# A change to a kernel

A Trainium2 kernel in raw Bass. Each change is traced through the code before it is run; then its result is given, and at the end why.

## The kernel

This version passes the check below. Parts that the changes do not touch are left out, as marked.

~~~python
import concourse.bass as bass
from concourse import mybir
from contextlib import ExitStack
import math
def lm_tower_kernel(
    nc: bass.Bass,
    tok_ids: bass.AP,
    var_ids: bass.AP,
    tok_table: bass.AP,
    fam_onehot: bass.AP,
    var_cols: bass.AP,
    var_int: bass.AP,
# ... lines 13 to 37 left out
):
# ... lines 39 to 42 left out
    P = 128
    BATCH, S = var_ids.shape
    JB = S // P
    NV, NF = fam_onehot.shape
    NG = 32
    IN, H = W1.shape
    D = W2.shape[1]
# ... lines 50 to 55 stand in the diff
    VW = NF + 4
    SEL = NF + NG
    CW = 2 + 2 * NF + 2 * NG
    GROUPS = N // 2
    TG = 3
    TILES = GROUPS * TG
    WR, AR, ER = 4, 6, 6
    BY_ACT = (2,5)
    ACC = JB * (1 + N - 2 * len(BY_ACT))
    LO, HI = 0.0001, 10.0
    MID, HALF = (HI + LO) / 2.0, (HI - LO) / 2.0
# ... lines 67 to 71 left out
    with ctx:
        def sb(name, shape, dt=f32):
            return ctx.enter_context(nc.sbuf_tensor(name, shape, dt))
        def sem(name):
            return ctx.enter_context(nc.semaphore(name))
        ident = sb("ident", [P, P])
        ident_bf = sb("ident_bf", [P, P], bf16)
        bidiag = sb("bidiag", [P, P + 1])
        before = sb("before", [P, P])
        ones = sb("ones", [P, P])
        shift = sb("shift", [P, P])
        edge = sb("edge", [P, P])
        avg = sb("avg", [P, P])
        avg_edge = sb("avg_edge", [P, P])
# ... lines 86 to 89 left out
        tok_sb = sb("tok_sb", [P, BATCH * JB], i32)
# ... lines 91 to 97 left out
        w1g = sb("w1g", [IN, H])
        b1_sb = sb("b1_sb", [H, 1])
        bias1 = sb("bias1", [H, 1])
        w2_sb = sb("w2_sb", [H + 1, D])
        scale_sb = sb("scale_sb", [H + 1, 1])
        abias_lo = sb("abias_lo", [P, N])
# ... lines 104 to 114 stand in the diff
        wq1_lo = sb("wq1_lo", [P, FF], bf16)
        wq1_hi = sb("wq1_hi", [DH, FF], bf16)
        w2raw = sb("w2raw", [P, FC, D])
        aw2_row = sb("aw2_row", [P, D])
        raw2_row = sb("raw2_row", [P, D])
        wq2 = sb("wq2", [P, FC, D], bf16)
# ... lines 121 to 126 left out
        aw1_col = sb("aw1_col", [P, FC])
        up_scale = sb("up_scale", [P, FC])
        up_bias = sb("up_bias", [P, FC])
        down_scale = sb("down_scale", [P, D])
        down_bias = sb("down_bias", [P, D])
        idx = sb("idx", [P, JB], i32)
        vid_b = sb("vid_b", [NV, S], i32)
        onehot = sb("onehot", [NV, S])
        feat = sb("feat", [P, JB, IN])
# ... lines 136 to 147 left out
        xhatT = sb("xhatT", [IN, S])
        hidT = sb("hidT", [H + 1, S])
        h0 = sb("h0", [P, JB, D])
        stat2 = sb("stat2", [P, JB, 6])
        mv2 = sb("mv2", [P, JB, 2])
        rstd2 = sb("rstd2", [P, JB])
# ... lines 154 to 160 stand in the diff
        soft = sb("soft", [P, JB, D])
        delta = sb("delta", [P, JB, D])
        junk = sb("junk", [P, JB, D])
        sumsq = sb("sumsq", [P, JB])
        rrms = sb("rrms", [P, JB])
        lnd = sb("lnd", [P, JB, 2 * P])
        root = sb("root", [P, JB, D])
# ... lines 168 to 170 left out
        lndT_lo = sb("lndT_lo", [P, S])
        lndT_hi = sb("lndT_hi", [P, S])
# ... lines 173 to 187 left out
        xqT = sb("xqT", [P, 2, S], bf16)
        up = sb("up", [P, FC, S])
        hq = sb("hq", [P, FC, S], bf16)
        h1b = sb("h1b", [P, JB, D])
        y = sb("y", [P, JB, D])
        v_ps = ctx.enter_context(nc.psum_tensor("v_ps", [P, 2, 512], f32))
# ... lines 194 to 199 stand in the diff
        k_ffn_step = sem("k_ffn_step")
        k_pool = sem("k_pool")
# ... lines 202 to 206 left out
        a_ready = sem("a_ready")
# ... lines 208 to 214 left out
        idx_done = sem("idx_done")
        gathered = sem("gathered")
# ... lines 217 to 219 left out
        mask_done = sem("mask_done")
# ... lines 221 to 225 left out
        xhat_done = sem("xhat_done")
# ... lines 227 to 231 left out
        h0_done = sem("h0_done")
        stat2_done = sem("stat2_done")
        rstd2_done = sem("rstd2_done")
        xn_done = sem("xn_done")
        xT_mm = sem("xT_mm")
# ... lines 237 to 242 stand in the diff
        sumsq_done = sem("sumsq_done")
        clamp_done = sem("clamp_done")
        bcur_done = sem("bcur_done")
        rrms_done = sem("rrms_done")
        delta_done = sem("delta_done")
        lnd_done = sem("lnd_done")
        root_done = sem("root_done")
        lndT_mm = sem("lndT_mm")
        lndT_done = sem("lndT_done")
        xin_mm = sem("xin_mm")
        xin_done = sem("xin_done")
        s_done = sem("s_done")
        skip_done = sem("skip_done")
        c_done = sem("c_done")
# ... lines 257 to 262 left out
        up_done = sem("up_done")
# ... lines 264 to 270 left out
        def after(eng, semaphore, value):
            if not isinstance(value, int) or value > 0:
                eng.wait_ge(semaphore, value)
        def let_pass(eng):
            eng.sem_inc(passed, 1)
        def passes(eng, body):
            body(-2, head=True, front=False, main=False, back=False)
            body(-1, head=True, front=True, main=False, back=False)
            body(0, head=True, front=True, main=True, back=False)
            body(1, head=True, front=True, main=True, back=True)
            with eng.Fori(2, BATCH - 2) as b:
                body(b, head=True, front=True, main=True, back=True)
            body(BATCH - 2, head=False, front=True, main=True, back=True)
            body(BATCH - 1, head=False, front=False, main=True, back=True)
# ... lines 285 to 294 stand in the diff
        @block.sync
# ... lines 296 to 302 stand in the diff
            const(gamma_sb[:, :], ln_gamma)
# ... lines 304 to 326 stand in the diff
                if head:
                    after(sp, onehot_done, b + 2)
                    sp.dma_start(vid_b[:, :], var_ids[bass.ds(b + 2, 1), :].broadcast_to([NV, S])).then_inc(vid_in, 16)
                if isinstance(b, int) and b == -2:
# ... lines 331 to 339 left out
            def store(row):
                sp.wait_ge(y_done, row + 1)
# ... lines 342 to 345 left out
            sp.wait_ge(stored, 16 * BATCH)
        @block.gpsimd
        def _(pool):
            made = [0]
            def const(ins):
                made[0] += 1
                ins.then_inc(k_pool, 1)
            def select_where(tile, width, base, fill, op=ALU.not_equal, step=-1, mult=1):
# ... lines 354 to 361 stand in the diff
            select_where(bidiag[:, :], P + 1, 0, 1.0)
            select_where(bidiag[:, :], P + 1, 1, 1.0)
            select_where(before[:, :], P, 0, 1.0, op=ALU.is_ge)
            select_where(shift[:, :], P, 1, 1.0)
            select_where(edge[:, :], P, -(P - 1), 1.0)
            select_where(avg[:, :], P, 0, 0.25)
# ... lines 368 to 371 left out
            const(pool.iota(col_id[:, :], pattern=[[1, NG]], base=0, channel_multiplier=0,
                            allow_small_or_imprecise_dtypes=True))
            assert made[0] == POOL_CONSTS
            pool.iota(feat[:, :, VW + NT], pattern=[[P, JB]], base=0, channel_multiplier=1,
                      allow_small_or_imprecise_dtypes=True).then_inc(k_pool, 1)
            pool.memset(minus_half[:, :], -0.5).then_inc(k_pool, 1)
# ... lines 378 to 384 stand in the diff
                let_pass(pool)
                pool.tensor_scalar(dst, var, scale, eps, ALU.mult, ALU.add).then_inc(done, 1)
                pool.wait_ge(done, value - 1)
                pool.tensor_tensor(dst, dst, minus_half[:, :], ALU.pow).then_inc(done, 1)
# ... lines 389 to 395 stand in the diff
                    pool.wait_ge(bcur_done, b + 1)
                    pool.wait_ge(s_done, b + 1)
                after(pool, v_ready, TILES * b + TG * (g - WR + 1))
# ... lines 399 to 407 left out
            def add_products(b, g):
# ... lines 409 to 412 left out
                for nn in range(2):
                    after(pool, prod_added, 2 * before_it + nn)
                    pool.tensor_tensor(acc[:, :, :], acc[:, :, :], prod[:, nn, :, :], ALU.add).then_inc(prod_added, 1)
            def body(b, head, front, main, back):
# ... lines 417 to 432 stand in the diff
                        power(rstd3[:, :], mv3[:, :, 1], LN_EPS, 1.0, rstd3_done, 3 * b - 1)
                        pool.wait_ge(rstd3_done, 3 * b - 1)
                        let_pass(pool)
                        pool.tensor_scalar(rstd3[:, :], rstd3[:, :], inv_a1[:, 0:1], None, ALU.mult).then_inc(rstd3_done, 1)
                    if back and k == 5:
                        after(pool, y_done, b - 1)
                        pool.tensor_tensor(h1b[:, :, :], h1[:, :, :],
                                           down_bias[:, :].unsqueeze(1).broadcast_to([P, JB, D]), ALU.add).then_inc(h1b_done, 1)
# ... lines 441 to 446 left out
                    if front and k == 12:
                        after(pool, acc_step, ACC * b + JB)
                        pool.wait_ge(xn_done, b + 2)
                        pool.tensor_tensor(skip0[:, :, :], xn[:, :, :],
                                           d_row[:, :].unsqueeze(1).broadcast_to([P, JB, D]), ALU.mult).then_inc(skip_done, 1)
# ... lines 452 to 461 left out
                    if back and k == 23:
                        pool.wait_ge(scaled, b)
                        after(pool, stored, 16 * (b - 1))
                        after(pool, h1b_done, b)
                        pool.tensor_tensor(y[:, :, :], xq_raw[:, :, :], h1b[:, :, :], ALU.add).then_inc(y_done, 1)
# ... lines 467 to 472 stand in the diff
            def make_abar(b, k):
                g, r = divmod(k, TG)
                tile = TILES * b + k
                after(act, scan_done, tile - AR + 1)
                if k == 0:
                    act.wait_ge(lndT_done, b + 1)
                src, bias = (lndT_lo, abias_lo[:, 2 * g + r:2 * g + r + 1]) if r < 2 else (lndT_hi, abias_hi[:, g:g + 1])
                nc.scalar.activation(abar[:, k % AR, :], src[:, :], ACT.Tanh, bias=bias, scale=-0.5).then_inc(a_ready, 1)
            def products(b, g):
                before_it = len(BY_ACT) * b + BY_ACT.index(g)
                act.wait_ge(c_done, 4 * b + 3)
                after(act, prod_added, 2 * before_it)
                for half in range(2):
                    act.wait_ge(eT_ready, 2 * (GROUPS * b + g) + half + 1)
                    for j in (2 * half, 2 * half + 1):
                        for nn in range(2):
# ... lines 489 to 495 stand in the diff
                        make_abar(b, ahead)
                    if front and ahead >= TILES:
                        make_abar(b + 1, ahead - TILES)
                    if main and k % TG == 1 and k // TG - 1 in BY_ACT:
                        products(b, k // TG - 1)
                    if front and k == 0:
                        act.wait_ge(xT_mm, b + 2)
                        nc.scalar.copy(xT_lo[:, :], side[:, 0, :])
# ... lines 504 to 521 stand in the diff
                        nc.scalar.activation(flat, flat, ACT.Ln, bias=1.0).then_inc(soft_log, 1)
                        nc.scalar.preload_act_table_set("gelu_and_others")
                    if head and k == 5:
                        act.wait_ge(var_mm, b + 3)
                        after(act, xhat_done, b + 2)
                        ps = side[:, 0, 0:JB * (VW + SEL)].rearrange("p (j f) -> p j f", j=JB)
                        nc.scalar.copy(feat[:, :, NT:NT + VW], ps[:, :, 0:VW])
                        nc.scalar.copy(select[:, :, :], ps[:, :, VW:VW + SEL]).then_inc(var_done, 1)
                    if front and k == 7:
                        act.wait_ge(soft_done, b + 2)
                        for j in range(JB):
                            last = nc.scalar.activation(junk[:, j, :], soft[:, j, :], ACT.Square, accum_out=sumsq[:, j:j + 1])
                        last.then_inc(sumsq_done, 1)
                    if back and k == 6:
                        act.wait_ge(xqT_mm, b)
                        nc.scalar.copy(xqT[:, 0, :], side_bf[:, 1, 0:S])
                        nc.scalar.copy(xqT[0:DH, 1, :], side_bf[0:DH, 1, S:2 * S]).then_inc(xqT_done, 1)
                    if back and k in UP_SLOT:
                        c, bank = UP_SLOT[k]
                        act.wait_ge(up_mm, FC * (b - 1) + c + 1)
                        if c == 0:
                            after(act, hq_done, 4 * (b - 1))
                        nc.scalar.activation(up[:, c, :], side[:, bank, :], ACT.Gelu, bias=up_bias[:, c:c + 1],
                                             scale=up_scale[:, c:c + 1]).then_inc(up_done, 1)
                    if back and k in (13, 17):
                        half = 0 if k == 13 else 1
# ... lines 548 to 571 stand in the diff
                    if head and k == 15:
                        act.wait_ge(hid_mm, b + 3)
                        nc.scalar.activation(hidT[0:H, :], side[0:H, 0, :], ACT.Gelu, bias=bias1[:, 0:1]).then_inc(hid_done, 1)
                    if head and k == 17:
                        act.wait_ge(h0_mm, b + 3)
# ... lines 577 to 587 stand in the diff
            dve.wait_ge(k_pool, POOL_ALL)
            dve.wait_ge(k_load, 16 * CONST_LOADS)
            nc.vector.tensor_copy(vintf[:, :], vint[:, :]).then_inc(k_step, 1)
# ... lines 591 to 602 left out
            nc.vector.tensor_tensor(bias1[:, :], side[0:H, 0, 0:1], b1_sb[:, :], ALU.add).then_inc(k_made, 1)
            dve.wait_ge(k_made, 1)
            def scan(b, k):
                tile = TILES * b + k
                dve.wait_ge(v_ready, tile + 1)
                dve.wait_ge(a_ready, tile + 1)
# ... lines 609 to 630 left out
            def statistics(src, stat, mv, done, value):
                for j in range(JB):
                    last = nc.vector.bn_stats(stat[:, j, :], src[:, j, :])
                last.then_inc(done, 1)
                dve.wait_ge(done, value - 1)
                let_pass(dve)
                for j in range(JB):
                    last = nc.vector.bn_aggr(mv[:, j, :], stat[:, j, :])
                last.then_inc(done, 1)
            def prepare_ffn(part):
                def link(ins):
                    prepared[0] += 1
                    ins.then_inc(k_ffn_step, 1)
                    dve.wait_ge(k_ffn_step, prepared[0])
                if part == 0:
                    dve.wait_ge(k_ffn_load, 16 * FFN_LOADS)
                    link(nc.vector.reciprocal(raw2_row[:, :], aw2_row[:, :]))
                    link(nc.vector.reduce_sum(a1[:, :], aa1_row[:, :], axis=AXX))
                    link(nc.vector.reduce_sum(a2[:, :], aa2_row[:, :], axis=AXX))
                    link(nc.vector.tensor_scalar(a1[:, :], a1[:, :], 1.0 / D, None, ALU.mult))
                    link(nc.vector.tensor_scalar(a2[:, :], a2[:, :], 1.0 / FF, None, ALU.mult))
                    link(nc.vector.reciprocal(inv_a1[:, :], a1[:, :]))
                    link(nc.vector.reciprocal(inv_a2[:, :], a2[:, :]))
                    link(nc.vector.tensor_scalar(cap[:, :], inv_a2[:, :], 10.0, QP, ALU.mult, ALU.min))
                    link(nc.vector.tensor_scalar(up_scale[:, :], aw1_col[:, :], a1[:, 0:1], None, ALU.mult))
                    link(nc.vector.tensor_scalar(down_scale[:, :], aw2_row[:, :], a2[:, 0:1], None, ALU.mult))
                if part == 1:
                    link(nc.vector.reciprocal(aw1_row[:, :], aw1_row[:, :]))
                if part in (2, 3, 4):
                    raw, inv, quant = (
                        (wraw_lo[:, :], aw1_row[:, :], wq1_lo[:, :]),
                        (wraw_hi[:, :], aw1_row[0:DH, :], wq1_hi[:, :]),
                        (w2raw[:, :, :], raw2_row[:, :].unsqueeze(1).broadcast_to([P, FC, D]), wq2[:, :, :]))[part - 2]
                    link(nc.vector.tensor_tensor(raw, raw, inv, ALU.mult))
                    link(nc.vector.tensor_scalar(raw, raw, QP, QN, ALU.min, ALU.max))
                    nc.vector.tensor_scalar(quant, raw, MAGIC, MAGIC, ALU.add, ALU.subtract).then_inc(k_ffn, 1)
            prepared = [0]
            def body(b, head, front, main, back):
                for k in range(TILES):
                    if main:
                        scan(b, k)
                        if k >= TG and k % TG == 2:
# ... lines 673 to 682 stand in the diff
                    if head and k == 0:
                        dve.wait_ge(vid_in, 16 * (b + 3))
                        nc.vector.tensor_scalar(onehot[:, :], vid_b[:, :], row_id[:, 0:1], None, ALU.is_equal).then_inc(onehot_done, 1)
# ... lines 686 to 688 left out
                    if main and k == 3:
                        after(dve, acc_step, ACC * b)
                        dve.wait_ge(c_done, 4 * b + 2)
                        nc.vector.tensor_copy(c_cur[:, :, :], c_next[:, :, :]).then_inc(c_done, 1)
                        nc.vector.reduce_sum(kappa[:, :], cb[:, :, :], axis=AXX).then_inc(c_done, 1)
                        dve.wait_ge(c_done, 4 * b + 4)
# ... lines 695 to 698 left out
                    if front and k == 6:
                        dve.wait_ge(soft_log, 3 * (b + 2))
                        nc.vector.scalar_tensor_tensor(soft[:, :, :], z[:, :, :], 0.0, soft[:, :, :], ALU.max,
                                                       ALU.add).then_inc(soft_done, 1)
                    if back and k == 5:
                        dve.wait_ge(rstd3_done, 3 * b)
                        after(dve, y_done, b - 1)
                        for j in range(JB):
                            last = nc.vector.tensor_scalar(xq_raw[:, j, :], h1[:, j, :], mv3[:, j, 0:1], rstd3[:, j:j + 1],
                                                           ALU.subtract, ALU.mult)
                        last.then_inc(xq_done, 1)
# ... lines 710 to 713 left out
                    if head and k == 7:
                        dve.wait_ge(idx_done, b + 3)
                        nc.vector.tensor_scalar(special[:, :], idx[:, :], 3.0, None, ALU.is_ge).then_inc(mask_done, 1)
                        dve.wait_ge(mask_done, 3 * (b + 2) + 1)
                        dve.wait_ge(gathered, 16 * JB * (b + 3))
                        after(dve, cum_mm, b + 2)
                        nc.vector.scalar_tensor_tensor(run[:, :, 0], feat[:, :, 0], 0.0, special[:, :],
                                                       ALU.is_gt, ALU.mult).then_inc(mask_done, 1)
                        dve.wait_ge(mask_done, 3 * (b + 2) + 2)
                        nc.vector.tensor_tensor(run[:, :, 1], feat[:, :, 1], run[:, :, 0], ALU.mult).then_inc(mask_done, 1)
# ... lines 724 to 793 left out
                    if head and k == 22:
                        dve.wait_ge(rstd2_done, 2 * (b + 3))
                        for j in range(JB):
                            last = nc.vector.tensor_scalar(xn[:, j, :], h0[:, j, :], mv2[:, j, 0:1], rstd2[:, j:j + 1],
                                                           ALU.subtract, ALU.mult)
                        last.then_inc(xn_done, 1)
            passes(dve, body)
        @block.tensor
        def _(pe):
            pe.wait_ge(k_pool, POOL_ALL)
            pe.wait_ge(k_load, 16 * CONST_LOADS)
            nc.tensor.matmul(side[0:H, 0, 0:1], w1_sb[:, :], beta_sb[:, :], start=True, stop=True).then_inc(k_bias, 1)
            pe.wait_ge(k_made, 1)
            def weigh(b, k):
# ... lines 808 to 812 left out
                for j in range(JB):
                    cols = P + 1 if j < JB - 1 else P
                    last = nc.tensor.matmul(v_ps[:, k % 2, j * P:j * P + cols], w[:, g % WR, j, r, :], bidiag[:, 0:cols],
                                            start=(j == 0), stop=(j == JB - 1), skip_group_check=True)
                last.then_inc(v_ready, 1)
            def turn(b, g):
                for half in range(2):
                    if g - 1 in BY_ACT:
                        pe.wait_ge(prod_ready, 2 * (len(BY_ACT) * b + BY_ACT.index(g - 1)) + half + 1)
                    else:
                        after(pe, acc_step, ACC * b + (steps_before(g) if g else 0) - JB * (1 - half))
                    if half == 0:
                        pe.wait_ge(scan_done, TILES * b + TG * (g + 1))
                    for r in range(TG):
                        for j in (2 * half, 2 * half + 1):
                            dst = (e_ps[:, j, r * D:r * D + P] if r < 2
                                   else e_ps[:, j, 0:2 * D].rearrange("p (a d) -> p a d", a=2)[:, :, P:D])
                            last = nc.tensor.transpose(dst, e[:, (TG * g + r) % ER, j * P:(j + 1) * P], ident[:, :])
                    last.then_inc(eT_ready, 1)
            def up_matmul(b, c, bank):
# ... lines 833 to 839 stand in the diff
                    if back and k == 0:
                        turn(b - 1, GROUPS - 1)
                    if k not in (1, 4, 7, 10, 13, 16, 19, 22) and main and k + 2 < TILES:
                        weigh(b, k + 2)
                    if k not in (1, 4, 7, 10, 13, 16, 19, 22) and front and k + 2 >= TILES:
                        weigh(b + 1, k + 2 - TILES)
                    if front and k == 0:
                        pe.wait_ge(xn_done, b + 2)
                        after(pe, lndT_done, b + 1)
                        after(pe, scaled, b - 1)
                        for j in range(JB):
                            nc.tensor.transpose(side[:, 0, j * P:(j + 1) * P], xn[:, j, 0:P], ident[:, :])
                        for j in range(JB):
                            last = nc.tensor.transpose(side[0:DH, 1, j * P:(j + 1) * P], xn[:, j, P:D], ident[:, :])
# ... lines 854 to 870 stand in the diff
                        pe.wait_ge(onehot_done, b + 3)
                        if front:
                            pe.wait_ge(soft_log, 3 * (b + 1) + 1)
                        for j in range(JB):
                            last = nc.tensor.matmul(side[:, 0, j * (VW + SEL):(j + 1) * (VW + SEL)],
                                                    onehot[:, j * P:(j + 1) * P], var_table[:, :], start=True, stop=True)
                        last.then_inc(var_mm, 1)
                    if back and k == 6:
                        pe.wait_ge(xq_done, 3 * b)
                        pe.wait_ge(k_ffn, 3)
                        if front:
                            pe.wait_ge(soft_log, 3 * (b + 1) + 1)
                        else:
                            pe.wait_ge(lndT_done, BATCH)
# ... lines 885 to 887 left out
                        for j in range(JB):
                            last = nc.tensor.transpose(side_bf[0:DH, 1, S + j * P:S + (j + 1) * P], xq[:, j, P:D], ident_bf[:, :])
                        last.then_inc(xqT_mm, 1)
# ... lines 891 to 906 left out
                    if front and k == 10:
                        if head:
                            pe.wait_ge(cum_done, 3 * (b + 3))
                        if back:
                            pe.wait_ge(up_done, FC * (b - 1) + 2)
                        for a in range(2):
                            nc.tensor.matmul(side[:, a, 0:2 * D], avg[:, :], xn[:, 2 * a:2 * a + 2, :], start=True, stop=False,
                                             skip_group_check=True)
                        nc.tensor.matmul(side[:, 0, D:2 * D], avg_edge[:, :], xn[:, 0, :], start=False, stop=True,
# ... lines 916 to 921 stand in the diff
                        pe.wait_ge(up_done, FC * (b - 1) + 2)
                        up_matmul(b, *UP_SLOT[k])
                    if head and k == 14:
                        pe.wait_ge(xhat_done, b + 3)
# ... lines 926 to 932 stand in the diff
                        last.then_inc(xhatT_mm, 1)
                    if head and k == 15:
                        pe.wait_ge(xhatT_done, b + 3)
                        let_pass(pe)
                        nc.tensor.matmul(side[0:H, 0, :], w1g[:, :], xhatT[:, :], start=True, stop=True).then_inc(hid_mm, 1)
                    if back and k in (14, 16):
                        pe.wait_ge(up_done, FC * (b - 1) + (4 if k == 14 else 5))
                        up_matmul(b, *UP_SLOT[k])
                    if head and k == 17:
                        pe.wait_ge(hid_done, b + 3)
                        if back:
                            pe.wait_ge(up_done, FC * b)
                        for j in range(JB):
# ... lines 946 to 962 stand in the diff
                            pe.wait_ge(lndT_done, b + 2)
                        for j in range(JB):
                            for c in range(FC):
                                last = nc.tensor.matmul(side[:, j // 2, (j % 2) * D:(j % 2 + 1) * D], hq[:, c, j * P:(j + 1) * P],
                                                        wq2[:, c, :], start=(c == 0), stop=(c == FC - 1))
                        last.then_inc(down_mm, 1)
# ... lines 969 to 974 left out
def kernel(**inputs):
# ... lines 976 to 987 left out
    arrays = dict(
        tok_ids=lanes(_np.asarray(inputs["x"])), var_ids=_np.asarray(inputs["itok_BS_0_511"]),
        tok_table=_np.stack([t["token_" + n] for n in ("has_int", "log_norm", "signed_norm", "is_zero", "is_one", "is_pow2")], 1),
# ... lines 991 to 994 left out
        tok_scale=t["scale"].reshape(1, 1),
        A_log_lo=A_log[:128], A_log_hi=_np.concatenate([A_log[128:, 0::2], A_log[128:, 1::2]], 0),
        D_param=row(a["D_param"]), W_bc=a["W_bc"], W_dt=a["W_dt"], W_dtp=a["W_dtp"], b_dt=row(a["b_dt"]),
        rms_scale=row(a["rms_scale"]),
# ... lines 999 to 1010 left out
~~~

## The check

Each version is built for the chip and then run in the instruction-level simulator with its race detector on. The run must end, and the outputs must be finite and agree with the reference within bounds. A version can fail by a data race, a semaphore race, a deadlock, NaN or inf, wrong values, a read of memory that it has not written, or a refusal by the build. The simulator fills memory that was never written with NaN and refuses most reads of bytes that still belong to an earlier tile. The race detector takes semaphore waits and drains, with what follows from them, as order. Queue order serves between TensorE's matmuls and transposes, except in the row-tile case below; on another engine it does not order a compute instruction's write after an earlier compute instruction's read, whatever the distance. It also counts as data races, when nothing orders them, two engines on one PSUM bank and 32-partition quadrant, reads included; two matmuls from different row tiles of one tiling mode into one bank and quadrant; and two Pool instructions in which different Q7 cores both read or both write the same 16 partitions, the cores being counted from each operand's start partition. A wait on an engine's compute instruction covers its earlier compute instructions. Most reads of SBUF or PSUM bytes last written under another tensor's name are refused, padding included.

## Change 1, to the kernel above

~~~diff
--- before.py
+++ after.py
@@ -50,6 +50,7 @@
     DH = D - P
     N = A_log_lo.shape[1]
     R = W_dt.shape[1]
+    XR = -(-(2 * N + R) // 32) * 32
     FF = ffn_w1T.shape[1]
     FC = FF // P
     NT = 6
@@ -104,11 +105,9 @@
         abias_hi = sb("abias_hi", [P, N // 2])
         d_row = sb("d_row", [P, D])
         rms_row = sb("rms_row", [P, D])
-        wbc_lo = sb("wbc_lo", [P, 2 * N])
-        wbc_hi = sb("wbc_hi", [DH, 2 * N])
-        wdt_lo = sb("wdt_lo", [P, R])
-        wdt_hi = sb("wdt_hi", [DH, R])
-        wdtp = sb("wdtp", [H + 1, D])
+        wx_lo = sb("wx_lo", [P, XR])
+        wx_hi = sb("wx_hi", [DH, XR])
+        wdtp = sb("wdtp", [XR + 1, D])
         wraw_lo = sb("wraw_lo", [P, FF])
         wraw_hi = sb("wraw_hi", [DH, FF])
         aw1_row = sb("aw1_row", [P, FF])
@@ -154,7 +153,7 @@
         xn = sb("xn", [P, JB, D])
         xT_lo = sb("xT_lo", [P, S])
         xT_hi = sb("xT_hi", [DH, S])
-        dtT = sb("dtT", [H + 1, S])
+        bcdtT = sb("bcdtT", [XR + 1, S])
         bc = sb("bc", [P, JB, 2 * N])
         b_cur = sb("b_cur", [P, JB, N])
         z = sb("z", [P, JB, D])
@@ -194,6 +193,7 @@
         e_ps = ctx.enter_context(nc.psum_tensor("e_ps", [P, JB, 512], f32))
         side = ctx.enter_context(nc.psum_tensor("side", [P, 2, 512], f32))
         side_bf = side[:, :, :].bitcast(bf16)
+        k_tok = sem("k_tok")
         k_load = sem("k_load")
         k_step = sem("k_step")
         passed = sem("passed")
@@ -237,6 +237,7 @@
         xT_done = sem("xT_done")
         dtbc_mm = sem("dtbc_mm")
         dtbc_done = sem("dtbc_done")
+        bc_done = sem("bc_done")
         pre_mm = sem("pre_mm")
         soft_log = sem("soft_log")
         soft_done = sem("soft_done")
@@ -285,10 +286,11 @@
             body(BATCH, head=False, front=False, main=False, back=True)
         def steps_before(g):
             return JB * (1 + 2 * (g - sum(o < g for o in BY_ACT)))
-        CONST_LOADS = 24
+        CONST_LOADS = 23
         FFN_LOADS = 7
-        PREPARE = [2, 8, 14, 15, 21]
-        POOL_CONSTS = 23
+        PREPARE = {(-2, 8): 0, (-2, 16): 1, (-1, 2): 2, (-1, 3): 3, (-1, 4): 4}
+        POOL_ZEROS = 3
+        POOL_CONSTS = 24
         POOL_ALL = POOL_CONSTS + 4
         UP_SLOT = {8: (0, 1), 9: (1, 1), 12: (2, 0), 13: (3, 1), 14: (4, 1), 16: (5, 1)}
         block = ctx.enter_context(nc.Block())
@@ -296,7 +298,7 @@
         def _(sp):
             def const(dst, src):
                 sp.dma_start(dst, src).then_inc(k_load, 16)
-            const(tok_sb[:, :], tok_ids)
+            sp.dma_start(tok_sb[:, :], tok_ids).then_inc(k_tok, 16)
             const(var_table[:, 0:NF], fam_onehot)
             const(var_table[:, NF:VW], var_cols)
             const(vint[:, :], var_int)
@@ -304,23 +306,11 @@
             const(beta_sb[:, :], ln_beta)
             const(w1_sb[:, :], W1)
             const(b1_sb[:, :], b1)
-            const(w2_sb[0:H, :], W2)
-            const(w2_sb[H:H + 1, :], b2)
-            const(scale_sb[:, :], tok_scale[0:1, :].broadcast_to([H + 1, 1]))
-            const(abias_lo[:, :], A_log_lo)
-            const(abias_hi[:, :], A_log_hi)
-            const(d_row[:, :], D_param[0:1, :].broadcast_to([P, D]))
-            const(rms_row[:, :], rms_scale[0:1, :].broadcast_to([P, D]))
-            const(wbc_lo[:, :], W_bc[0:P, :])
-            const(wbc_hi[:, :], W_bc[P:D, :])
-            const(wdt_lo[:, :], W_dt[0:P, :])
-            const(wdt_hi[:, :], W_dt[P:D, :])
-            sp.wait_ge(k_pool, POOL_CONSTS)
-            const(wdtp[0:R, :], W_dtp)
-            const(wdtp[H:H + 1, :], b_dt)
-            const(aw1_col[:, :], alpha_w1_col)
-            const(up_bias[:, :], ffn_b1)
-            const(down_bias[:, :], ffn_b2[0:1, :].broadcast_to([P, D]))
+            sp.wait_ge(k_pool, POOL_ZEROS)
+            const(wx_lo[:, 0:2 * N], W_bc[0:P, :])
+            const(wx_hi[:, 0:2 * N], W_bc[P:D, :])
+            const(wdtp[2 * N:2 * N + R, :], W_dtp)
+            const(wdtp[XR:XR + 1, :], b_dt)
             def ffn_const(dst, src):
                 sp.dma_start(dst, src).then_inc(k_ffn_load, 16)
             def body(b, head, front, main, back):
@@ -354,8 +344,23 @@
                 pool.wait_ge(k_pool, made[0])
                 const(pool.affine_select(out=tile, in_=tile, compare_op=op, fill=fill, base=base,
                                          pattern=[[step, width]], channel_multiplier=mult))
+            def gather(b):
+                after(pool, mask_done, 3 * (b + 2))
+                pool.tensor_copy(idx[:, :], tok_sb[:, bass.ds((b + 2) * JB, JB)]).then_inc(idx_done, 1)
+                after(pool, xhat_done, b + 2)
+                pool.wait_ge(idx_done, b + 3)
+                let_pass(pool)
+                for j in range(JB):
+                    pool.indirect_dma_start(
+                        out=feat[:, j, 0:NT], out_offset=None, in_=tok_table,
+                        in_offset=bass.IndirectOffsetOnAxis(ap=idx[:, j:j + 1], axis=0)).then_inc(gathered, 16)
+            for tile in (wx_lo, wx_hi, wdtp):
+                const(pool.memset(tile[:, :], 0.0))
+            assert made[0] == POOL_ZEROS
+            pool.wait_ge(k_tok, 16)
+            gather(-2)
             for tile, value in ((ident, 0.0), (ident_bf, 0.0), (bidiag, 0.0), (before, 0.0), (ones, 1.0),
-                                (shift, 0.0), (edge, 0.0), (avg, 0.0), (avg_edge, 0.0), (wdtp, 0.0), (dtT, 0.0)):
+                                (shift, 0.0), (edge, 0.0), (avg, 0.0), (avg_edge, 0.0)):
                 const(pool.memset(tile[:, :], value))
             select_where(ident[:, :], P, 0, 1.0)
             select_where(ident_bf[:, :], P, 0, 1.0)
@@ -378,7 +383,7 @@
             pool.wait_ge(k_pool, POOL_CONSTS + 2)
             pool.memset(hidT[H:H + 1, :], 1.0).then_inc(k_pool, 1)
             pool.wait_ge(k_pool, POOL_CONSTS + 3)
-            pool.memset(dtT[H:H + 1, :], 1.0).then_inc(k_pool, 1)
+            pool.memset(bcdtT[XR:XR + 1, :], 1.0).then_inc(k_pool, 1)
             pool.wait_ge(k_pool, POOL_ALL)
             pool.wait_ge(k_load, 16 * CONST_LOADS)
             def power(dst, var, eps, scale, done, value):
@@ -389,7 +394,7 @@
             def build_w(b, g):
                 slot = g % WR
                 if g == 0:
-                    pool.wait_ge(dtbc_done, b + 1)
+                    pool.wait_ge(bc_done, b + 1)
                     after(pool, w_ready, GROUPS * b)
                     let_pass(pool)
                     pool.tensor_copy(b_cur[:, :, :], bc[:, :, 0:N]).then_inc(bcur_done, 1)
@@ -417,16 +422,8 @@
                 for k in range(TILES):
                     if main and k % TG == 2 and k < TILES - 2 * TG:
                         build_w(b, k // TG + 2)
-                    if head and k == 0:
-                        after(pool, mask_done, 3 * (b + 2))
-                        pool.tensor_copy(idx[:, :], tok_sb[:, bass.ds((b + 2) * JB, JB)]).then_inc(idx_done, 1)
-                        after(pool, xhat_done, b + 2)
-                        pool.wait_ge(idx_done, b + 3)
-                        let_pass(pool)
-                        for j in range(JB):
-                            pool.indirect_dma_start(
-                                out=feat[:, j, 0:NT], out_offset=None, in_=tok_table,
-                                in_offset=bass.IndirectOffsetOnAxis(ap=idx[:, j:j + 1], axis=0)).then_inc(gathered, 16)
+                    if head and k == 0 and not (isinstance(b, int) and b == -2):
+                        gather(b)
                     if back and k == 4:
                         pool.wait_ge(k_ffn, 3)
                         pool.wait_ge(stat3_done, 2 * b)
@@ -467,6 +464,21 @@
             passes(pool, body)
         @block.scalar
         def _(act):
+            def const(dst, src):
+                act.dma_start(dst, src).then_inc(k_load, 16)
+            const(w2_sb[0:H, :], W2)
+            const(w2_sb[H:H + 1, :], b2)
+            const(scale_sb[:, :], tok_scale[0:1, :].broadcast_to([H + 1, 1]))
+            const(abias_lo[:, :], A_log_lo)
+            const(abias_hi[:, :], A_log_hi)
+            const(d_row[:, :], D_param[0:1, :].broadcast_to([P, D]))
+            const(rms_row[:, :], rms_scale[0:1, :].broadcast_to([P, D]))
+            const(aw1_col[:, :], alpha_w1_col)
+            const(up_bias[:, :], ffn_b1)
+            const(down_bias[:, :], ffn_b2[0:1, :].broadcast_to([P, D]))
+            act.wait_ge(k_pool, POOL_ZEROS)
+            const(wx_lo[:, 2 * N:2 * N + R], W_dt[0:P, :])
+            const(wx_hi[:, 2 * N:2 * N + R], W_dt[P:D, :])
             act.wait_ge(k_pool, POOL_ALL)
             act.wait_ge(k_load, 16 * CONST_LOADS)
             act.wait_ge(k_made, 1)
@@ -489,7 +501,27 @@
                             n = 2 * g + nn
                             last = nc.scalar.mul(prod[:, nn, j, :], e_ps[:, j, nn * D:(nn + 1) * D], c_cur[:, j, n:n + 1])
                     last.then_inc(prod_ready, 1)
+            def clamp(b):
+                act.wait_ge(delta_done, b + 2)
+                nc.scalar.activation(delta[:, :, :], delta[:, :, :], ACT.Tanh, bias=-MID / HALF,
+                                     scale=1.0 / HALF).then_inc(clamp_done, 1)
+                nc.scalar.preload_act_table_set("natural_log_exp_and_others")
+                act.wait_ge(clamp_done, b + 2)
+                after(act, lndT_mm, b + 1)
+                nc.scalar.activation(lnd[:, :, 0:D], delta[:, :, :], ACT.Ln, bias=MID, scale=HALF)
+                nc.scalar.activation(lnd[:, :, D:2 * P], delta[:, :, P:D], ACT.Ln, bias=MID,
+                                     scale=HALF).then_inc(lnd_done, 1)
+                act.wait_ge(lnd_done, b + 2)
+                after(act, s_done, b + 1)
+                nc.scalar.activation(root[:, :, :], lnd[:, :, 0:D], ACT.Exp, scale=0.5).then_inc(root_done, 1)
+                nc.scalar.preload_act_table_set("gelu_and_others")
+            def copy_lndT(b):
+                act.wait_ge(lndT_mm, b + 2)
+                after(act, a_ready, TILES * (b + 1))
+                nc.scalar.copy(lndT_lo[:, :], side[:, 0, :])
+                nc.scalar.copy(lndT_hi[:, :], side[:, 1, :]).then_inc(lndT_done, 1)
             def body(b, head, front, main, back):
+                first_front = isinstance(b, int) and b == -1
                 for k in range(TILES):
                     ahead = k + 4
                     if main and ahead < TILES:
@@ -504,18 +536,19 @@
                         nc.scalar.copy(xT_hi[:, :], side[0:DH, 1, :]).then_inc(xT_done, 1)
                     if front and k == 2:
                         act.wait_ge(dtbc_mm, b + 2)
-                        nc.scalar.copy(dtT[0:R, :], side[0:R, 0, :])
-                        after(act, bcur_done, b + 1)
-                        after(act, c_done, 4 * b + 2)
-                        nc.scalar.copy(bc[:, :, :], side[:, 1, 0:JB * 2 * N].rearrange("p (j n) -> p j n", j=JB)).then_inc(dtbc_done, 1)
+                        nc.scalar.copy(bcdtT[0:XR, :], side[0:XR, 0, :]).then_inc(dtbc_done, 1)
                     if front and k == 3:
                         act.wait_ge(pre_mm, b + 2)
                         flat = soft[:, :, :].rearrange("p (a j) d -> p a (j d)", a=2)
+                        after(act, bcur_done, b + 1)
+                        after(act, c_done, 4 * b + 2)
+                        nc.scalar.copy(bc[:, :, :], side[:, 0, 2 * D:2 * D + JB * 2 * N].rearrange(
+                            "p (j n) -> p j n", j=JB)).then_inc(bc_done, 1)
                         after(act, delta_done, b + 1)
+                        nc.scalar.copy(z[:, :, :].rearrange("p (a j) d -> p a (j d)", a=2), side[:, :, 0:2 * D])
+                        nc.scalar.activation(flat, side[:, :, 0:2 * D], ACT.Abs).then_inc(soft_log, 1)
                         let_pass(act)
                         nc.scalar.preload_act_table_set("natural_log_exp_and_others")
-                        nc.scalar.copy(z[:, :, :].rearrange("p (a j) d -> p a (j d)", a=2), side[:, :, 0:2 * D])
-                        nc.scalar.activation(flat, side[:, :, 0:2 * D], ACT.Abs).then_inc(soft_log, 1)
                         act.wait_ge(soft_log, 3 * (b + 1) + 1)
                         nc.scalar.activation(flat, flat, ACT.Exp, scale=-1.0).then_inc(soft_log, 1)
                         act.wait_ge(soft_log, 3 * (b + 1) + 2)
@@ -548,24 +581,17 @@
                         part = up[:, half * (FC // 2):(half + 1) * (FC // 2), :]
                         act.wait_ge(up_done, FC * (b - 1) + (half + 1) * (FC // 2))
                         nc.scalar.mul(part, part, inv_a2[:, 0:1]).then_inc(hq_scaled, 1)
-                    if front and k == 11:
-                        act.wait_ge(delta_done, b + 2)
-                        nc.scalar.activation(delta[:, :, :], delta[:, :, :], ACT.Tanh, bias=-MID / HALF,
-                                             scale=1.0 / HALF).then_inc(clamp_done, 1)
-                        nc.scalar.preload_act_table_set("natural_log_exp_and_others")
-                        act.wait_ge(clamp_done, b + 2)
-                        after(act, lndT_mm, b + 1)
-                        nc.scalar.activation(lnd[:, :, 0:D], delta[:, :, :], ACT.Ln, bias=MID, scale=HALF)
-                        nc.scalar.activation(lnd[:, :, D:2 * P], delta[:, :, P:D], ACT.Ln, bias=MID,
-                                             scale=HALF).then_inc(lnd_done, 1)
-                        act.wait_ge(lnd_done, b + 2)
-                        after(act, s_done, b + 1)
-                        nc.scalar.activation(root[:, :, :], lnd[:, :, 0:D], ACT.Exp, scale=0.5).then_inc(root_done, 1)
-                        nc.scalar.preload_act_table_set("gelu_and_others")
+                    if front and k == 10 and first_front:
+                        clamp(b)
                     if front and k == 10:
                         act.wait_ge(xin_mm, b + 2)
                         nc.scalar.copy(xin[:, :, :].rearrange("p (a j) d -> p a (j d)", a=2),
                                        side[:, :, 0:2 * D]).then_inc(xin_done, 1)
+                    if front and k == 11:
+                        if first_front:
+                            copy_lndT(b)
+                        else:
+                            clamp(b)
                     if head and k == 14:
                         act.wait_ge(xhatT_mm, b + 3)
                         nc.scalar.copy(xhatT[:, :], side[0:IN, 0, :]).then_inc(xhatT_done, 1)
@@ -577,11 +603,8 @@
                         after(act, skip_done, 2 * (b + 2))
                         nc.scalar.copy(h0[:, :, :].rearrange("p (a j) d -> p a (j d)", a=2),
                                        side[:, :, 0:2 * D]).then_inc(h0_done, 1)
-                    if front and k == 19:
-                        act.wait_ge(lndT_mm, b + 2)
-                        after(act, a_ready, TILES * (b + 1))
-                        nc.scalar.copy(lndT_lo[:, :], side[:, 0, :])
-                        nc.scalar.copy(lndT_hi[:, :], side[:, 1, :]).then_inc(lndT_done, 1)
+                    if front and k == 19 and not first_front:
+                        copy_lndT(b)
             passes(act, body)
         @block.vector
         def _(dve):
@@ -673,10 +696,10 @@
                             accumulate(b, k // TG - 1)
                     if back and k == 2:
                         accumulate(b - 1, GROUPS - 1)
-                    if isinstance(b, int) and b == -1 and k in PREPARE:
-                        prepare_ffn(PREPARE.index(k))
+                    if isinstance(b, int) and (b, k) in PREPARE:
+                        prepare_ffn(PREPARE[b, k])
                     if main and k == 0:
-                        dve.wait_ge(dtbc_done, b + 1)
+                        dve.wait_ge(bc_done, b + 1)
                         after(dve, c_done, 4 * b)
                         nc.vector.tensor_copy(c_next[:, :, :], bc[:, :, N:2 * N]).then_inc(c_done, 1)
                         nc.vector.tensor_tensor(cb[:, :, :], bc[:, :, 0:N], bc[:, :, N:2 * N], ALU.mult).then_inc(c_done, 1)
@@ -833,7 +856,21 @@
                 nc.tensor.matmul(side[:, bank, :], wq1_lo[:, c * P:(c + 1) * P], xqT[:, 0, :], start=True, stop=False)
                 nc.tensor.matmul(side[:, bank, :], wq1_hi[:, c * P:(c + 1) * P], xqT[0:DH, 1, :], start=False,
                                  stop=True).then_inc(up_mm, 1)
+            def turn_lnd(b, head):
+                pe.wait_ge(lnd_done, b + 2)
+                if isinstance(b, int) and b == -1:
+                    pe.wait_ge(xin_done, b + 2)
+                elif head:
+                    pe.wait_ge(h0_done, b + 3)
+                else:
+                    pe.wait_ge(up_done, FC * b)
+                for j in range(JB):
+                    nc.tensor.transpose(side[:, 0, j * P:(j + 1) * P], lnd[:, j, 0:P], ident[:, :])
+                for j in range(JB):
+                    last = nc.tensor.transpose(side[:, 1, j * P:(j + 1) * P], lnd[:, j, P:2 * P], ident[:, :])
+                last.then_inc(lndT_mm, 1)
             def body(b, head, front, main, back):
+                first_front = isinstance(b, int) and b == -1
                 for k in range(TILES):
                     if main and k and k % TG == 0:
                         turn(b, k // TG - 1)
@@ -854,17 +891,17 @@
                         last.then_inc(xT_mm, 1)
                     if front and k == 2:
                         pe.wait_ge(xT_done, b + 2)
-                        nc.tensor.matmul(side[0:R, 0, :], wdt_lo[:, :], xT_lo[:, :], start=True, stop=False)
-                        nc.tensor.matmul(side[0:R, 0, :], wdt_hi[:, :], xT_hi[:, :], start=False, stop=True)
-                        for j in range(JB):
-                            dst = side[:, 1, j * 2 * N:(j + 1) * 2 * N]
-                            nc.tensor.matmul(dst, xT_lo[:, j * P:(j + 1) * P], wbc_lo[:, :], start=True, stop=False)
-                            last = nc.tensor.matmul(dst, xT_hi[:, j * P:(j + 1) * P], wbc_hi[:, :], start=False, stop=True)
+                        nc.tensor.matmul(side[0:XR, 0, :], wx_lo[:, :], xT_lo[:, :], start=True, stop=False)
+                        last = nc.tensor.matmul(side[0:XR, 0, :], wx_hi[:, :], xT_hi[:, :], start=False, stop=True)
                         last.then_inc(dtbc_mm, 1)
                     if front and k == 3:
                         pe.wait_ge(dtbc_done, b + 2)
-                        for j in range(JB):
-                            last = nc.tensor.matmul(side[:, j // 2, (j % 2) * D:(j % 2 + 1) * D], dtT[:, j * P:(j + 1) * P],
+                        let_pass(pe)
+                        for j in range(JB):
+                            nc.tensor.transpose(side[:, 0, 2 * D + j * 2 * N:2 * D + (j + 1) * 2 * N],
+                                                bcdtT[0:2 * N, j * P:(j + 1) * P], ident[0:2 * N, 0:2 * N])
+                        for j in range(JB):
+                            last = nc.tensor.matmul(side[:, j // 2, (j % 2) * D:(j % 2 + 1) * D], bcdtT[:, j * P:(j + 1) * P],
                                                     wdtp[:, :], start=True, stop=True)
                         last.then_inc(pre_mm, 1)
                     if head and k == 5:
@@ -916,6 +953,8 @@
                                          skip_group_check=True)
                         nc.tensor.matmul(side[:, 1, 0:2 * D], avg_edge[:, :], xn[:, 1:3, :], start=False, stop=True,
                                          skip_group_check=True).then_inc(xin_mm, 1)
+                    if front and k == 11 and first_front:
+                        turn_lnd(b, head)
                     if back and k in (12, 13):
                         if front:
                             pe.wait_ge(xin_done, b + 2)
@@ -926,7 +965,7 @@
                         if back:
                             pe.wait_ge(up_done, FC * (b - 1) + 3)
                         elif front:
-                            pe.wait_ge(xin_done, b + 2)
+                            pe.wait_ge(lndT_done, b + 2)
                         let_pass(pe)
                         for j in range(JB):
                             last = nc.tensor.transpose(side[0:IN, 0, j * P:(j + 1) * P], xhat[:, j, :], ident[:, :])
@@ -946,17 +985,8 @@
                             last = nc.tensor.matmul(side[:, j // 2, (j % 2) * D:(j % 2 + 1) * D], hidT[:, j * P:(j + 1) * P],
                                                     w2_sb[:, :], start=True, stop=True)
                         last.then_inc(h0_mm, 1)
-                    if front and k == 19:
-                        pe.wait_ge(lnd_done, b + 2)
-                        if head:
-                            pe.wait_ge(h0_done, b + 3)
-                        else:
-                            pe.wait_ge(up_done, FC * b)
-                        for j in range(JB):
-                            nc.tensor.transpose(side[:, 0, j * P:(j + 1) * P], lnd[:, j, 0:P], ident[:, :])
-                        for j in range(JB):
-                            last = nc.tensor.transpose(side[:, 1, j * P:(j + 1) * P], lnd[:, j, P:2 * P], ident[:, :])
-                        last.then_inc(lndT_mm, 1)
+                    if front and k == 19 and not first_front:
+                        turn_lnd(b, head)
                     if back and k == 21:
                         pe.wait_ge(hq_done, 4 * b)
                         if front:
~~~

### Trace

1. Diff, in order.
- `XR` is added.
- `wbc_*`/`wdt_*` become `wx_lo`/`wx_hi`; `wdtp` and `dtT` are resized and `dtT` becomes `bcdtT`.
- Semaphores `k_tok` and `bc_done` are new. `CONST_LOADS` becomes 23, `POOL_ZEROS` 3, `POOL_CONSTS` 24, and `PREPARE` a dict.
- SP: `tok_sb` is loaded on `k_tok`; many loads move to ACT; some wait on `POOL_ZEROS`.
- Pool: three zero memsets and `gather(-2)` move to the front; `build_w` waits on `bc_done`.
- ACT: new loads; `clamp` and `copy_lndT` become helpers, earlier at b=-1; the `bc` copy moves to k=3 and bank 0.
- DVE: `PREPARE` positions change, and a wait becomes `bc_done`.
- PE: one fused projection into bank 0, transposes at k=3, `turn_lnd`, and a changed wait at head k=14.

2. Shapes. `lnd` is [P, JB, 2P] and holds D columns plus a copy of P:D in D:2P, so D=192 and DH=64. Groups (2,5), k up to 23 and `k not in (1,...,22)` fit N=16, GROUPS=8, TILES=24, with 2N=32. `S` fills one bank of 512 floats, so JB=4. R is not printed; for R up to 32, XR is 64. `side[:, 0, 2*D + ...]` ends at 384+4·32=512, exactly the bank.

3. Load count. SP keeps `fam_onehot`, `var_cols`, `var_int`, gamma, beta, `W1` and `b1`: 7. Four follow after the wait: 11. ACT issues 10 and then 2: 23 in all, equal to `CONST_LOADS`. Every printed wait on `k_load` asks for the full 16·23, so two issuing queues on one semaphore leave no ambiguity there. Pool constants: 23 − 2 + 3 = 24, which agrees.

4. Could the early waits stall? SP issues the `tok_sb` load first; Pool runs three memsets without waits, then `pool.wait_ge(k_tok, 16)`. SP and ACT wait on `k_pool` at 3, which those memsets give. `gather(-2)` has `mask_done` and `xhat_done` values of 0, so `after` emits nothing; `idx_done` at 1 follows its own copy. No cycle here.

5. Are all bytes written before being read? `wx_lo`/`wx_hi` are zeroed, then columns 0:32 and 32:32+R are loaded after the `POOL_ZEROS` wait. `wdtp` is zeroed over all `XR + 1` rows, then rows 32:32+R and `XR` are loaded. `bcdtT[XR:XR + 1]` is set to ones by Pool after waits, and rows 0:`XR` come from the ACT copy. The pre matmul with K=`XR + 1` therefore has zeros in the unused `wdtp` rows against finite values. The memset at partition `XR` is separated from its Pool neighbours by `k_pool` waits.

6. Bank 0 at front k=2 and 3. PE waits `xT_done`, writes `side[0:XR, 0, :]`, and ACT copies it and raises `dtbc_done`. PE then transposes `bcdtT[0:32, ...]` into columns 384:512 and runs the pre matmuls into 0:384. A later `start=True` clears the written bits of the bank but not its data, as the Trainium skill's PSUM page states, so the transposed values survive. ACT reads them after `pre_mm`, and the next PE users wait on `soft_log` at 3(b+1)+1, raised by the later Abs. The overwrite of `bc` waits `bcur_done` b+1 and `c_done` 4b+2, which cover the readers of row b. Nothing is unordered.

7. ACT table order. Abs now runs before the preload of the log set. The skill's ScalarE page lists abs among the cheap functions present in every set, so it needs no switch.

8. `PREPARE`. Part 0 at (-2, 8) waits for `k_ffn_load` at 16·7, whose issue belongs to SP's b=-2 body; part order 0..4 is kept. The seven load lines themselves are left out. Closed as far as the printed lines go.

9. First front pass, b=-1. ACT k=10 runs `clamp(-1)`, waiting `delta_done` ≥ 1, then the `xin` copy. The line producing `delta_done` is left out. PE k=11 runs `turn_lnd`: `lnd_done` ≥ 1 and `xin_done` ≥ 1. ACT k=11 runs `copy_lndT(-1)`: `lndT_mm` ≥ 1, no `a_ready` wait, and `lndT_done` becomes 1. PE head k=14 takes `elif front` (back is False): `pe.wait_ge(lndT_done, b + 2)`, value 1. It is met, and it also keeps the xhat transposes off a bank still being copied.

10. The same branch at b=0. `passes` runs `body(0, head=True, front=True, main=True, back=False)`. Does the branch apply there too? Yes: head is True, back is False and front is True, so PE at k=14 waits `lndT_done` ≥ 2.

11. Who raises `lndT_done` from 1 to 2? The only printed increment is the end of `copy_lndT`. At b=0 `first_front = isinstance(b, int) and b == -1` is False, so ACT calls it at `if front and k == 19 and not first_front`. It first waits `lndT_mm` ≥ 2, and that increment is in PE's `turn_lnd(0, head)`, reached at PE k=19 of b=0. PE is at k=14 in program order and cannot reach k=19. ACT meanwhile stops at its own k=14 on `act.wait_ge(xhatT_mm, b + 3)` = 3, which PE raises only after the blocked transposes.

12. Could another count supply it? Elsewhere PE waits `lndT_done` ≥ BATCH once front is over, so the count is one per row: 1 after b=-1, 2 after b=0. No second increment falls between. The old line waited `xin_done` ≥ 2, which ACT raises at k=10 of b=0; the new value is right for b=-1 only. From b=1 onward back is True and the `up_done` branch is taken, so the stall is at b=0 alone, on every schedule.

13. Weighing. The fused projection, bank reuse and load counts close. The wait at PE head k=14 of b=0 depends on PE's own k=19 in the same body, a certain cycle through ACT. No race or unwritten read was found in the traced steps ahead of it. The forecast is a deadlock, found when the simulator stops advancing.

Verdict before the run: it deadlocks (chance of passing: 3 in 100).

### Result

The version deadlocked.

~~~text
DeadlockException: Deadlock detected!
simulate(): machine quiescent with 10 timeline(s) still parked — deadlock:
  Core 0: PE waits for ACT, ACT waits for PE.
  The program has branches, so an instruction said to be still to come may never run.
  Core 0: PE is stuck at I-3804 (EventSemaphore, just before kernel.py:971): lndT_done (Sem156) is 1 and must be >= 2. ACT I-910 (TensorCopy, kernel.py:522) would add 1, but comes 20 instructions after I-879, where ACT is stuck; 3 more instructions would add to it.
  Core 0: ACT is stuck at I-879 (TensorCopy, kernel.py:597): xhatT_mm (Sem131) is 2 and must be >= 3. PE I-3808 (Matmult, kernel.py:971) would add 1, but comes 4 instructions after I-3804, where PE is stuck; 2 more instructions would add to it.
  Core 0: SP is stuck at I-5554 (FusedRegOps, just before kernel.py:319): onehot_done (Sem121) is 3 and must be >= 4. DVE I-2025 (TensorScalarPtr, kernel.py:708) would add 1, but comes 54 instructions after I-1932, where DVE is stuck; 1 more instruction would add to it.
  Core 0: DVE is stuck at I-1932 (EventSemaphore, just before kernel.py:633): v_ready (Sem110) is 17 and must be >= 18. PE I-3828 (Matmult, kernel
~~~

## Trying a fix

Trace steps 10 to 12 found it: PE at head `k == 14` of b=0 needs `lndT_done` >= 2 but sees 1, while ACT is stuck on `xhatT_mm` >= 3 before its `copy_lndT`. A repair can confine the new wait to b=-1 and give b=0 back its `xin_done` wait.

~~~diff
--- before.py
+++ after.py
@@ -965,6 +965,8 @@
                         if back:
                             pe.wait_ge(up_done, FC * (b - 1) + 3)
+                        elif first_front:
+                            pe.wait_ge(lndT_done, b + 2)
                         elif front:
-                            pe.wait_ge(lndT_done, b + 2)
+                            pe.wait_ge(xin_done, b + 2)
                         let_pass(pe)
                         for j in range(JB):
~~~

At b=0 PE now waits for `xin_done` >= 2, which ACT raises at `k == 10`, before its own stop at `k == 14`; the copy has then left both banks, and `turn_lnd` comes only at `k == 19`. At b=-1 the `lndT_done` wait still guards the early `copy_lndT`. No count changes. The remaining risk is a fault in the steady or last passes, which the stalled run never reached, such as the moved `bc` copy. Chance of passing: 88 in 100.

The patched version passed the check.

The patched version ended its run with outputs within bounds, so the cycle is gone at b=0 and the forecast's doubt about the later passes, the moved `bc` copy included, is closed for the simulator; it was not run on a chip. The patch cures the fault. It restores the old `xin_done` wait for b=0 alone, adds no order beyond the old version's there, and gives up no part of the change.

## Why change 1 failed

Two in-order streams deadlock when each waits for an increment that stands behind the other's wait; the rule comes from the code and the message. Before the change the `elif front` branch asked for `xin_done`, which ACT raises at k=10 in both passes that take it. A chip would hang too: the Trainium skill's page on debugging hangs lists unsatisfiable semaphore waits as a cause.

The trace in hindsight. The forecast of a deadlock was right. Steps 10 and 11 decided it: the branch also runs at b=0, where the copy still stands at k=19. Step 8 rested on left-out FFN load lines, step 9 on a left-out `delta_done` line, and step 2 inferred D, N and JB. The failing run got past b=-1 and the patched version passes, so those doubts close for the simulator. The trace named no second fault, and the run showed none.

To carry over. When a producer is moved earlier for one peeled pass only, evaluate every wait switched to its semaphore in each pass that shares the branch, and check that neither the increment nor any work it waits for lies behind that wait on the waiting engine.
